# Down projection with tokens on the PSUM partitions, high half of the activation rounded on ScalarE, final transposes removed

A Trainium2 kernel in raw Bass, reviewed for correctness before it was run.

## The reference

~~~python
import numpy as np
import jax
import jax.numpy as jnp
def _softmax(x, axis=-1):
    return jax.nn.softmax(x, axis=axis)
def _gelu(x):
    return jax.nn.gelu(x, approximate=True)
def _silu(x):
    return jax.nn.silu(x)
def _sigmoid(x):
    return jax.nn.sigmoid(x)
def _layernorm(x, axis=-1, eps=1e-05):
    m = jnp.mean(x, axis=axis, keepdims=True)
    v = jnp.var(x, axis=axis, keepdims=True)
    return (x - m) / jnp.sqrt(v + eps)
def _scatter_add(tgt, idx, src, axis=0):
    return tgt.at[idx].add(src)
def _segment_sum(src, seg, n):
    return jax.ops.segment_sum(src, seg, n)
kernel_name = 'mk_flamingo_gated_d1_seqx_r8_158b79'
def setup_inputs(seed: int=0):
    np.random.seed(seed)
    _w = jnp.asarray
    def _rec_inputs():
        import jax
        import jax.numpy as jnp
        _rk = jax.random.key(seed)
        x = -7.109e-05 + 0.9999 * jax.random.normal(jax.random.fold_in(_rk, 1), (4, 256, 256), jnp.float32)
        _lenS = 256 - jax.random.randint(jax.random.fold_in(_rk, 7), (4,), 0, max(1, 256 // 4) + 1, jnp.int32)
        _lenS2 = 256 - jax.random.randint(jax.random.fold_in(_rk, 8), (4,), 0, max(1, 256 // 4) + 1, jnp.int32)
        _ctx_512P = jax.random.normal(jax.random.fold_in(_rk, 11), (4, 16, 64), jnp.float32)
        _ctx_512c = jax.random.dirichlet(jax.random.fold_in(_rk, 511), 0.3 * jnp.ones((16,), jnp.float32), (4, 256))
        _ctx_512t = jnp.einsum('bsk,bkd->bsd', _ctx_512c, _ctx_512P)
        _ctx_512t = _ctx_512t * jax.lax.rsqrt(jnp.mean(jnp.square(_ctx_512t)) + 1e-12) * 0.953939
        ctx_512 = 2.81802e-05 + 1.00001 * (_ctx_512t + 0.3 * jax.random.normal(jax.random.fold_in(_rk, 611), (4, 256, 64), jnp.float32))
        _g = jax.random.normal(jax.random.fold_in(_rk, 9001), (2, 1), jnp.float32)
        _g = jnp.sign(_g) * jnp.maximum(jnp.abs(_g), 1.0) + (_g == 0) * 1.0
        g_xattn = _g[0]
        g_ffn = _g[1]
        return (x, ctx_512, g_xattn, g_ffn)
    x, ctx_512, g_xattn, g_ffn = _rec_inputs()
    def _L0_xattn_setup():
        import jax, jax.numpy as jnp
        import numpy as np
        EPS = 1e-06
        IMAGE_DIMS = 256
        key = jax.random.key(seed)
        k1, k2, k3 = jax.random.split(key, 3)
        B, I, J, D = (16, 256, 256, 64)
        p = jax.random.normal(k1, (B, I, J), dtype=jnp.float32)
        k_v = jax.random.normal(k2, (B, J, D), dtype=jnp.float32)
        W_k = jax.random.normal(k3, (D, D), dtype=jnp.float32) * (1.0 / np.sqrt(D))
        b_k = jnp.zeros((D,), dtype=jnp.float32)
        ln_gamma = jnp.ones((J,), dtype=jnp.float32)
        ln_beta = jnp.zeros((J,), dtype=jnp.float32)
        return {'p': p, 'k_v': k_v, 'W_k': W_k, 'b_k': b_k, 'ln_gamma': ln_gamma, 'ln_beta': ln_beta}
    _L0_xattn_all = _L0_xattn_setup()
    _L0_xattn_in = {k: v for k, v in _L0_xattn_all.items() if k in ('W_k', 'b_k', 'ln_gamma', 'ln_beta')}
    del _L0_xattn_all
    def _L0_ffn_setup():
        import jax, jax.numpy as jnp
        import numpy as np
        N_EXPERTS = 16
        TOP_K = 4
        N_GROUP = 4
        TOPK_GROUP = 2
        NORM_TOPK = True
        ROUTED_SCALE = 2.5
        H = 256
        F_MOE = 128
        F_SHARED = 256
        B, S = (2, 256)
        def _route(hidden, gate_weight, bias):
            T = hidden.shape[0]
            epg = N_EXPERTS // N_GROUP
            logits = hidden @ gate_weight.T
            scores = jax.nn.sigmoid(logits)
            scores_for_choice = scores + bias[None, :]
            grp = scores_for_choice.reshape(T, N_GROUP, epg)
            group_scores = jax.lax.top_k(grp, 2)[0].sum(-1)
            group_idx = jax.lax.top_k(group_scores, TOPK_GROUP)[1]
            group_mask = jax.nn.one_hot(group_idx, N_GROUP, dtype=jnp.bool_).any(1)
            score_mask = jnp.repeat(group_mask, epg, axis=-1)
            masked = jnp.where(score_mask, scores_for_choice, -jnp.inf)
            topk_idx = jax.lax.top_k(masked, TOP_K)[1]
            topk_weight = jnp.take_along_axis(scores, topk_idx, axis=1)
            return (topk_weight, topk_idx)
        def _swiglu(x, gw, uw, dw):
            return jax.nn.silu(x @ gw.T) * (x @ uw.T) @ dw.T
        key = jax.random.key(seed)
        ks = jax.random.split(key, 9)
        std = 0.02
        return {'hidden_states': jax.random.normal(ks[0], (B, S, H), jnp.float32), 'gate_weight': jax.random.normal(ks[1], (N_EXPERTS, H), jnp.float32) * std, 'e_score_correction_bias': jnp.zeros((N_EXPERTS,), jnp.float32), 'gate_w': jax.random.normal(ks[2], (N_EXPERTS, F_MOE, H), jnp.float32) * std, 'up_w': jax.random.normal(ks[3], (N_EXPERTS, F_MOE, H), jnp.float32) * std, 'down_w': jax.random.normal(ks[4], (N_EXPERTS, H, F_MOE), jnp.float32) * std, 'sh_gate_w': jax.random.normal(ks[5], (F_SHARED, H), jnp.float32) * std, 'sh_up_w': jax.random.normal(ks[6], (F_SHARED, H), jnp.float32) * std, 'sh_down_w': jax.random.normal(ks[7], (H, F_SHARED), jnp.float32) * std}
    _L0_ffn_all = _L0_ffn_setup()
    _L0_ffn_in = {k: v for k, v in _L0_ffn_all.items() if k in ('gate_weight', 'e_score_correction_bias', 'gate_w', 'up_w', 'down_w', 'sh_gate_w', 'sh_up_w', 'sh_down_w')}
    del _L0_ffn_all
    return {'x': x, 'ctx_512': ctx_512, 'g_xattn': g_xattn, 'g_ffn': g_ffn, 'L0_xattn_W_k': _L0_xattn_in['W_k'], 'L0_xattn_b_k': _L0_xattn_in['b_k'], 'L0_xattn_ln_gamma': _L0_xattn_in['ln_gamma'], 'L0_xattn_ln_beta': _L0_xattn_in['ln_beta'], 'L0_ffn_gate_weight': _L0_ffn_in['gate_weight'], 'L0_ffn_e_score_correction_bias': _L0_ffn_in['e_score_correction_bias'], 'L0_ffn_gate_w': _L0_ffn_in['gate_w'], 'L0_ffn_up_w': _L0_ffn_in['up_w'], 'L0_ffn_down_w': _L0_ffn_in['down_w'], 'L0_ffn_sh_gate_w': _L0_ffn_in['sh_gate_w'], 'L0_ffn_sh_up_w': _L0_ffn_in['sh_up_w'], 'L0_ffn_sh_down_w': _L0_ffn_in['sh_down_w']}
def reference(x, ctx_512, g_xattn, g_ffn, L0_xattn_W_k, L0_xattn_b_k, L0_xattn_ln_gamma, L0_xattn_ln_beta, L0_ffn_gate_weight, L0_ffn_e_score_correction_bias, L0_ffn_gate_w, L0_ffn_up_w, L0_ffn_down_w, L0_ffn_sh_gate_w, L0_ffn_sh_up_w, L0_ffn_sh_down_w):
    import jax
    import jax.numpy as jnp
    def _L0_xattn_ref(p, k_v, W_k, b_k, ln_gamma, ln_beta):
        import jax, jax.numpy as jnp
        import numpy as np
        EPS = 1e-06
        IMAGE_DIMS = 256
        kv = k_v @ W_k.T + b_k
        out = jnp.einsum('bij,bjd->bid', p, kv)
        scale = IMAGE_DIMS ** (-0.5)
        sim = jnp.einsum('bid,bjd->bij', out, kv) * scale
        mu = jnp.mean(sim, axis=-1, keepdims=True)
        var = jnp.var(sim, axis=-1, keepdims=True)
        sim = (sim - mu) * jax.lax.rsqrt(var + EPS) * ln_gamma + ln_beta
        attn = jax.nn.softmax(sim, axis=-1)
        return attn
    def _L0_ffn_ref(hidden_states, gate_weight, e_score_correction_bias, gate_w, up_w, down_w, sh_gate_w, sh_up_w, sh_down_w):
        import jax, jax.numpy as jnp
        import numpy as np
        N_EXPERTS = 16
        TOP_K = 4
        N_GROUP = 4
        TOPK_GROUP = 2
        NORM_TOPK = True
        ROUTED_SCALE = 2.5
        H = 256
        F_MOE = 128
        F_SHARED = 256
        B, S = (2, 256)
        def _route(hidden, gate_weight, bias):
            T = hidden.shape[0]
            epg = N_EXPERTS // N_GROUP
            logits = hidden @ gate_weight.T
            scores = jax.nn.sigmoid(logits)
            scores_for_choice = scores + bias[None, :]
            grp = scores_for_choice.reshape(T, N_GROUP, epg)
            group_scores = jax.lax.top_k(grp, 2)[0].sum(-1)
            group_idx = jax.lax.top_k(group_scores, TOPK_GROUP)[1]
            group_mask = jax.nn.one_hot(group_idx, N_GROUP, dtype=jnp.bool_).any(1)
            score_mask = jnp.repeat(group_mask, epg, axis=-1)
            masked = jnp.where(score_mask, scores_for_choice, -jnp.inf)
            topk_idx = jax.lax.top_k(masked, TOP_K)[1]
            topk_weight = jnp.take_along_axis(scores, topk_idx, axis=1)
            return (topk_weight, topk_idx)
        def _swiglu(x, gw, uw, dw):
            return jax.nn.silu(x @ gw.T) * (x @ uw.T) @ dw.T
        Bh, Sh, Hh = hidden_states.shape
        hidden = hidden_states.reshape(-1, Hh)
        topk_weight, topk_idx = _route(hidden, gate_weight, e_score_correction_bias)
        if NORM_TOPK:
            topk_weight = topk_weight / (topk_weight.sum(-1, keepdims=True) + 1e-20)
        topk_weight = topk_weight * ROUTED_SCALE
        one_hot = jax.nn.one_hot(topk_idx, N_EXPERTS, dtype=topk_weight.dtype)
        weight_matrix = (one_hot * topk_weight[..., None]).sum(1)
        g = jnp.einsum('th,nfh->ntf', hidden, gate_w)
        u = jnp.einsum('th,nfh->ntf', hidden, up_w)
        act = jax.nn.silu(g) * u
        routed = jnp.einsum('ntf,nhf,tn->th', act, down_w, weight_matrix)
        out = routed + _swiglu(hidden, sh_gate_w, sh_up_w, sh_down_w)
        return out.reshape(Bh, Sh, Hh)
    x = x + jnp.tanh(g_xattn[0]) * _L0_xattn_ref(_layernorm(x, axis=-1), ctx_512, L0_xattn_W_k, L0_xattn_b_k, L0_xattn_ln_gamma, L0_xattn_ln_beta)
    x = x + jnp.tanh(g_ffn[0]) * _L0_ffn_ref(_layernorm(x, axis=-1), L0_ffn_gate_weight, L0_ffn_e_score_correction_bias, L0_ffn_gate_w, L0_ffn_up_w, L0_ffn_down_w, L0_ffn_sh_gate_w, L0_ffn_sh_up_w, L0_ffn_sh_down_w)
    return x
_drawn_inputs = setup_inputs
def setup_inputs(seed=0):
    import zlib
    import numpy as np
    out = dict(_drawn_inputs(seed))
    spreads = {'L0_xattn_b_k': (0.0, 0.8),
     'L0_xattn_ln_gamma': (1.0, 0.6),
     'L0_xattn_ln_beta': (0.0, 0.8),
     'L0_ffn_e_score_correction_bias': (0.0, 0.627)}
    factors = {'ctx_512': 8.0,
     'L0_xattn_W_k': 8.0,
     'L0_ffn_gate_weight': 5.303,
     'L0_ffn_gate_w': 4.044,
     'L0_ffn_up_w': 3.998,
     'L0_ffn_down_w': 3.993,
     'L0_ffn_sh_gate_w': 3.598,
     'L0_ffn_sh_up_w': 3.561,
     'L0_ffn_sh_down_w': 3.559}
    for name, (base, spread) in spreads.items():
        noise = np.random.default_rng([zlib.crc32(name.encode()), seed]).standard_normal(out[name].shape)
        drawn = base * np.exp(spread * noise) if base else spread * noise
        out[name] = jnp.asarray(drawn.astype(out[name].dtype))
    for name, factor in factors.items():
        out[name] = (out[name] * factor).astype(out[name].dtype)
    return out
~~~

## The kernel before

This version passed the check below.

Parts that the change does not touch are left out, as marked.

~~~python
from contextlib import ExitStack
import concourse.bass as bass
from concourse import mybir
F32 = mybir.dt.float32
F32R = mybir.dt.float32r
ALU = mybir.AluOpType
ACT = mybir.ActivationFunctionType
AX = mybir.AxisListType
P = 128
B, S, D = 4, 256, 256
CD = 64
E, FE = 16, 128
FS = 256
GROUPS, TOPK_GROUPS, TOPK = 4, 2, 4
ROUTED_SCALE = 2.5
NT = B * S // P
HALF = 4
HTOK = HALF * P
C = D // P
NSH = FS // P
NF = NSH + E
WCOL = 2 * C * P + D
GU = 2 * C * P
SIM_SCALE = float(D) ** -0.5
LN_EPS, SIM_EPS = 1e-5, 1e-6
PEN = float(2.0 ** 127)
OUT_OF_GROUP = -PEN / 2
WEIGHTED_LAST = (NSH, NSH + 1)
V_GAMMA, V_BETA, V_BIAS, V_GATES = 0, S, 2 * S, 2 * S + E
VROW = 2 * S + E + 2
def build(nc, x, ctxw, vecs, route_w, w_packed, out):
# ... lines 32 to 34 left out
    weight_rows = nc.dram_tensor("weight_rows", (2 * E, HTOK), F32, kind="Internal").ap()
    with ExitStack() as ctx:
        def sb(name, shape, dt=F32):
            return ctx.enter_context(nc.sbuf_tensor(name, shape, dt))
        def sem(name):
            return ctx.enter_context(nc.semaphore(name))
        bank = [ctx.enter_context(nc.psum_tensor(f"bank{i}", [P, 512], F32)) for i in range(8)]
        gate_ps, up_ps = bank[0:2], bank[2:4]
        acc_ps = [bank[4:6], bank[6:8]]
        kv_ps, kvT_ps = bank[4], [bank[5], bank[6], bank[5], bank[5]]
        lnT_ps = [bank[0], bank[1], bank[6], bank[7]]
        qT_ps = [bank[2], bank[3], bank[6], bank[7]]
        sim_ps = [bank[0], bank[1], bank[6], bank[7]]
        hT_ps = [bank[2], bank[3], bank[6], bank[7]]
        logitT_ps, logit_ps = [bank[4], bank[6]], [bank[5], bank[7]]
        first_row_ps = bank[6]
        fin_ps = [bank[4], bank[5], bank[0], bank[1]]
        ident = sb("ident", [P, P])
        before = sb("before", [P, GROUPS, GROUPS])
        zeros = sb("zeros", [P, HTOK], F32R)
        half_neg = sb("half_neg", [P, 2])
        vec = sb("vec", [P, VROW])
        gamma, beta = vec[:, V_GAMMA:V_GAMMA + S], vec[:, V_BETA:V_BETA + S]
        gamma_scaled = sb("gamma_scaled", [P, S])
        gates = sb("gates", [P, 2])
        cw = sb("cw", [CD + 1, B * S + CD])
        gw = sb("gw", [P, C, E])
        gw_parts = sb("gw_parts", [P, C, 2 * E], F32R)
        kv = sb("kv", [P, NT, CD])
# ... lines 64 to 98 left out
        pick_w = sb("pick_w", [P, HALF, E])
        w_sum = sb("w_sum", [P, HALF])
        w_rec = sb("w_rec", [P, HALF])
        w_tok = sb("w_tok", [P, 2, E, HALF])
        w_blk = sb("w_blk", [P, 2, E * HALF])
        w_raw = sb("w_raw", [P, NF, WCOL])
        w_hi, w_lo = sb("w_hi", [P, 2, WCOL], F32R), sb("w_lo", [P, 2, WCOL], F32R)
        w_row = sb("w_row", [P, 2, HTOK])
        silu_g = sb("silu_g", [P, 2, HTOK])
        weighted = sb("weighted", [P, 2, HTOK])
        act_f = sb("act_f", [P, 2, HTOK])
        act_hi, act_lo = sb("act_hi", [P, 2, HTOK], F32R), sb("act_lo", [P, 2, HTOK], F32R)
        ffnT = sb("ffnT", [P, 2, C, HTOK])
        x_in = [sem(f"x_in{b}") for b in range(B)]
        ctxw_in, vec_in, gw_in = sem("ctxw_in"), sem("vec_in"), sem("gw_in")
        w_in = [sem(f"w_in{i}") for i in range(2)]
        row_in = [sem(f"row_in{i}") for i in range(2)]
        rows_out = [sem(f"rows_out{c}") for c in range(2)]
        out_done = sem("out_done")
        ident_ready, consts_ready = sem("ident_ready"), sem("consts_ready")
        gates_ready, zeros_ready, warm_done = sem("gates_ready"), sem("zeros_ready"), sem("warm_done")
        kv_done, kvT_done = sem("kv_done"), sem("kvT_done")
        kv_ready, kvT_ready = sem("kv_ready"), sem("kvT_ready")
        dve_order = sem("dve_order")
        var_ready, rstd_ready = sem("var_ready"), sem("rstd_ready")
        def per_batch(name):
            return [sem(f"{name}{b}") for b in range(B)]
        ln_ready, lnT_done, lnT_ready = per_batch("ln_ready"), per_batch("lnT_done"), per_batch("lnT_ready")
        qT_done, qT_ready = per_batch("qT_done"), per_batch("qT_ready")
# ... lines 128 to 130 left out
        hid_ready, hT_done = per_batch("hid_ready"), per_batch("hT_done")
        hThi_ready, hTlo_ready = per_batch("hThi_ready"), per_batch("hTlo_ready")
        scaled_ready, gamma_ready, shift_ready = sem("scaled_ready"), sem("gamma_ready"), sem("shift_ready")
        gwhi_ready, gwlo_ready = sem("gwhi_ready"), sem("gwlo_ready")
        logitT_done, logitT_ready = sem("logitT_done"), sem("logitT_ready")
        logit_done, route_logit_ready, score_ready = sem("logit_done"), sem("route_logit_ready"), sem("score_ready")
        weights_ready, blk_ready, first_row_done = sem("weights_ready"), sem("blk_ready"), sem("first_row_done")
        hi_gu, hi_d = sem("hi_gu"), sem("hi_d")
        lo_gu, lo_d = sem("lo_gu"), sem("lo_d")
        gate_done, up_done, down_done = sem("gate_done"), sem("up_done"), sem("down_done")
        silu_done, weighted_done = sem("silu_done"), sem("weighted_done")
        act_done, acthi_done, actlo_done = sem("act_done"), sem("acthi_done"), sem("actlo_done")
        ffn0_ready, ffn1_ready = sem("ffn0_ready"), sem("ffn1_ready")
        fin_done, res_ready = sem("fin_done"), sem("res_ready")
        block = ctx.enter_context(nc.Block())
        def tiles(b):
            return (2 * b, 2 * b + 1)
        def batch_cols(b):
            return slice(b % 2 * S, (b % 2 + 1) * S)
        def spans(first):
            return (slice(0, S), slice(S, HTOK)) if first == 2 * NF - 1 else (slice(0, HTOK),)
        def summed(b):
            return NF if b < 2 else 2 * NF + 1
        def each_step(eng, step, between):
            def straight(first, last):
                for k in range(first, last):
                    step(k, k % 2, k)
                    for piece in between.get(k, ()):
                        piece()
            def loop(first, last):
                with eng.Fori(first // 2, last // 2) as j:
                    for s in range(2):
                        step(2 * j + s, s, first)
            straight(0, NF + 2)
            loop(NF + 2, 2 * NF - 2)
            straight(2 * NF - 2, 2 * NF)
        @block.sync
        def _(sp):
# ... lines 169 to 189 left out
            with sp.Fori(ahead // 2, NF // 2) as j:
                for s in range(2):
                    sp.wait_ge(w_in[s], 16 * j)
                    load_slice(2 * j + s, s)
                    sp.wait_ge(act_done, 2 * j + (s + 1 - ahead + NSH))
                    load_row(2 * j + (s + 2 - ahead), s)
            with sp.Fori(NF // 2, NF // 2 + (E - 2 - (NF - ahead)) // 2) as j:
                for s in range(2):
                    sp.wait_ge(act_done, 2 * j + (s + 1 - ahead + NSH))
                    load_row(2 * j + (s + 2 - ahead), s)
            write_rows(1)
            for c in range(2):
                sp.wait_ge(rows_out[c], 32)
            with sp.Fori(E // 2, E) as j:
                for s in range(2):
                    sp.wait_ge(act_done, 2 * j + (s - 1 + 2 * NSH))
                    load_row(2 * j + s, s)
            for b in range(B):
                sp.wait_ge(res_ready, b + 1)
                sp.dma_start(out_v[:, 2 * b:2 * b + 2, :], x1[:, 2 * b:2 * b + 2, :]).then_inc(out_done, 16)
            sp.wait_ge(out_done, 16 * B)
        @block.gpsimd
        def _(pool):
            nc.gpsimd.memset(half_neg[:], -0.5).then_inc(consts_ready, 1)
            nc.gpsimd.memset(ident[:], 0.0).then_inc(ident_ready, 1)
            pool.wait_ge(ident_ready, 1)
            nc.gpsimd.affine_select(out=ident[:], in_=ident[:], compare_op=ALU.not_equal, fill=1.0,
# ... lines 217 to 224 left out
            def root(layer, b):
# ... lines 226 to 228 left out
                nc.gpsimd.tensor_tensor(rstd[:, layer, t], var_eps[:, layer, t], half_neg[:], ALU.pow)\
                  .then_inc(rstd_ready, 1)
            def low(k, n, par, cols, high, done):
                pool.wait_ge(high, k + 1)
                nc.gpsimd.tensor_tensor(w_lo[:, par, cols], w_raw[:, bass.ds(n, 1), cols].rearrange("p o c -> p (o c)"),
                                        w_hi[:, par, cols].bitcast(F32), ALU.subtract).then_inc(done, 1)
            def low_gu(k, n, par):
                low(k, n, par, slice(0, GU), hi_gu, lo_gu)
# ... lines 237 to 253 left out
            pool.wait_ge(scaled_ready, 1)
            nc.gpsimd.tensor_tensor(x1[:, 3, :], prob[:, 3, :], xs[:, 3, :], ALU.add).then_inc(x1_ready[1], 1)
            root(2, 0)
            root(2, 1)
# ... lines 258 to 263 left out
        def _(act):
            act.dma_start(cw[:], ctxw).then_inc(ctxw_in, 16)
            act.dma_start(vec[:], vecs.partition_broadcast(P).rearrange("p o v -> p (o v)")).then_inc(vec_in, 16)
            act.dma_start(gw[:], route_w.rearrange("(c p) e -> p c e", p=P)).then_inc(gw_in, 16)
            def high(n, par, cols, done):
                nc.scalar.copy(w_hi[:, par, cols], w_raw[:, bass.ds(n, 1), cols].rearrange("p o c -> p (o c)"))\
                  .then_inc(done, 1)
            def high_gu(k, n, par, landed, free=True):
                if landed is not None:
                    act.wait_ge(w_in[par], landed)
                if free:
                    act.wait_ge(up_done, k - 1)
                high(n, par, slice(0, GU), hi_gu)
            def high_d(k, n, par, free=True):
                if free:
                    act.wait_ge(down_done, k - 1)
                high(n, par, slice(GU, WCOL), hi_d)
            def kvT_copy(b):
                act.wait_ge(kvT_done, b + 1)
                nc.scalar.copy(kvT[:, b * S:(b + 1) * S], kvT_ps[b][0:CD, batch_cols(b)]).then_inc(kvT_ready, 1)
            def kv_copy(h):
                act.wait_ge(kv_done, h + 1)
                nc.scalar.copy(kv[:, HALF * h:HALF * h + HALF, :].rearrange("p t d -> p (t d)"),
                               kv_ps[:, 0:HALF * CD]).then_inc(kv_ready, 1)
            def ln_copy(b):
                act.wait_ge(lnT_done[b], 1)
                nc.scalar.copy(lnT[:, b, :, :].rearrange("p c t -> p (c t)"), lnT_ps[b][:, :])\
                  .then_inc(lnT_ready[b], 1)
            def q_copy(b):
                act.wait_ge(qT_done[b], 1)
                nc.scalar.copy(qT[:, b, :], qT_ps[b][0:CD, 0:S]).then_inc(qT_ready[b], 1)
            def softmax_exp(b):
                act.wait_ge(max_ready[b], 1)
                for t in tiles(b):
                    nc.scalar.activation(prob[:, t, :], logit[:, t, :], ACT.Exp, bias=neg_max[:, t:t + 1],
                                         accum_out=exp_sum[:, t:t + 1]).then_inc(exp_ready[b], 1)
            def hidden_high(b):
                act.wait_ge(hT_done[b], 1)
                nc.scalar.copy(hT_hi[:, b // 2, :, b % 2 * S:(b % 2 + 1) * S],
                               hT_ps[b][:, :].rearrange("p (c t) -> p c t", c=C)).then_inc(hThi_ready[b], 1)
            def logitT_copy(h):
                act.wait_ge(logitT_done, h + 1)
                nc.scalar.copy(logitT[:, h, :], logitT_ps[h][0:2 * E, :]).then_inc(logitT_ready, 1)
            def logit_exp(h):
                act.wait_ge(route_logit_ready, h + 1)
                nc.scalar.activation(inv_score[:, h, :, :], route_logit[:, h, :, :], ACT.Exp, scale=-1.0)\
                  .then_inc(score_ready, 1)
            def step(k, par, first):
                act.wait_ge(gate_done, k + 1)
                if first >= 2:
                    act.wait_ge(act_done, k - 1)
                nc.scalar.activation(silu_g[:, par, :], gate_ps[par][:, :], ACT.Silu).then_inc(silu_done, 1)
                if first in table_change:
                    table_change[first]()
                base = 0 if first + 2 < NF else NF
                if first + 2 < 2 * NF:
                    high_gu(k + 2, k + (2 - base), par, None if base else 8 * (k + (2 - par)) + 16)
                base = 0 if first + 1 < NF else NF
                if first + 1 < 2 * NF:
                    high_d(k + 1, k + (1 - base), 1 - par, first >= 1)
            def ffn_copy(b):
                act.wait_ge(down_done, summed(b))
                nc.scalar.copy(ffnT[:, b // 2, 0, batch_cols(b)], acc_ps[b // 2][0][:, batch_cols(b)])\
                  .then_inc(ffn0_ready, 1)
            table_change = {6: lambda: (softmax_exp(2), softmax_exp(3)), 15: lambda: logit_exp(1)}
            kv_copy(0)
            kvT_copy(0)
            kvT_copy(1)
            act.wait_ge(vec_in, 16)
            nc.scalar.activation(gates[:], vec[:, V_GATES:V_GATES + 2], ACT.Tanh).then_inc(gates_ready, 1)
            nc.scalar.activation(gamma_scaled[:], gamma, ACT.Copy, scale=SIM_SCALE).then_inc(gamma_ready, 1)
            act.wait_ge(gw_in, 16)
            nc.scalar.copy(gw_parts[:, :, 0:E], gw[:]).then_inc(gwhi_ready, 1)
            ln_copy(0)
            ln_copy(1)
            q_copy(0)
            high_gu(0, 0, 0, 16, False)
            q_copy(1)
            act.wait_ge(shift_ready, 1)
            for t in range(HALF, NT):
                nc.scalar.activation(ln[:, t, :], xs[:, t, :], ACT.Identity, scale=rstd[:, 0, t:t + 1],
# ... lines 345 to 353 left out
            q_copy(3)
            act.wait_ge(scale_ready[1], 1)
            nc.scalar.activation(prob[:, 3, :], prob[:, 3, :], ACT.Copy, scale=attn_scale[:, 3:4])\
              .then_inc(scaled_ready, 1)
            high_d(0, 0, 0, False)
            high_gu(1, 1, 1, 16, False)
            hidden_high(0)
            hidden_high(1)
            logitT_copy(0)
            logit_exp(0)
            each_step(act, step, {
                12: [lambda: hidden_high(2), lambda: hidden_high(3)],
                13: [lambda: logitT_copy(1)],
                NF: [lambda: ffn_copy(0), lambda: ffn_copy(1)],
            })
            ffn_copy(2)
            ffn_copy(3)
        @block.vector
        def _(dve):
            order = [0]
            def mark(ins):
                order[0] += 1
                ins.then_inc(dve_order, 1)
                return order[0]
            def link(ins):
                dve.wait_ge(dve_order, mark(ins))
            def mean_var(layer, b, source, scale2, eps):
                marks = [mark(nc.vector.bn_stats(stats[:, layer, t, :], source(t))) for t in tiles(b)]
                for t, stats_done in zip(tiles(b), marks):
                    dve.wait_ge(dve_order, stats_done)
                    ins = nc.vector.bn_aggr(meanvar[:, layer, t, :], stats[:, layer, t, :])
                link(ins)
                ts = slice(2 * b, 2 * b + 2)
                nc.vector.tensor_scalar(var_eps[:, layer, ts], meanvar[:, layer, ts, 1], scale2, eps,
                                        ALU.mult, ALU.add).then_inc(var_ready, 1)
            def normalise(layer, b, n_root, source, dst, ready):
                dve.wait_ge(rstd_ready, n_root)
                for t in tiles(b):
                    nc.vector.tensor_scalar(dst[:, t, :], source[:, t, :], meanvar[:, layer, t, 0:1],
                                            rstd[:, layer, t:t + 1], ALU.subtract, ALU.mult).then_inc(ready[b], 1)
            def x_stats(b):
                dve.wait_ge(x_in[b], 16)
# ... lines 396 to 401 left out
            def sim_centre(b):
                for t in tiles(b):
                    nc.vector.scalar_tensor_tensor(centred[:, t, :], sim_of(b, t), meanvar[:, 1, t, 0:1], gamma_scaled[:],
                                                   ALU.subtract, ALU.mult).then_inc(sim_read[b], 1)
            def sim_logits(b, n_root):
                dve.wait_ge(rstd_ready, n_root)
# ... lines 408 to 421 left out
            def residual(b, ts=None):
                dve.wait_ge(scale_ready[b], 1)
                for t in ts or tiles(b):
                    nc.vector.scalar_tensor_tensor(x1[:, t, :], prob[:, t, :], attn_scale[:, t:t + 1], xs[:, t, :],
                                                   ALU.mult, ALU.add).then_inc(x1_ready[b], 1)
            def x1_stats(b):
                dve.wait_ge(x1_ready[b], 2)
# ... lines 429 to 435 left out
            def step(k, par, first):
                dve.wait_ge(silu_done, k + 1)
                gated = silu_g
                late = first in WEIGHTED_LAST
# ... lines 440 to 447 left out
                if first >= 2:
                    dve.wait_ge(actlo_done, k - 1)
                for toks in spans(first):
                    ins = nc.vector.tensor_tensor(act_f[:, par, toks], up_ps[par][:, toks], gated[:, par, toks],
                                                  ALU.mult)
                    if not late:
                        ins.then_inc(act_done, 1)
                if late:
                    link(ins)
                    if first == NSH:
                        dve.wait_ge(first_row_done, 1)
                        row = first_row_ps[:, :]
                    else:
                        dve.wait_ge(row_in[par], 16)
                        row = w_row[:, par, :]
                    ins = nc.vector.tensor_tensor(act_f[:, par, :], act_f[:, par, :], row, ALU.mult)
                    ins.then_inc(act_done, 1)
                if first >= 2:
                    dve.wait_ge(down_done, k - 1)
                for s, toks in enumerate(spans(first)):
                    dve.wait_ge(act_done, k + (s + 1))
                    nc.vector.tensor_copy(act_hi[:, par, toks], act_f[:, par, toks]).then_inc(acthi_done, 1)
                for s, toks in enumerate(spans(first)):
                    dve.wait_ge(acthi_done, k + (s + 1))
                    nc.vector.tensor_tensor(act_lo[:, par, toks], act_f[:, par, toks],
                                            act_hi[:, par, toks].bitcast(F32), ALU.subtract).then_inc(actlo_done, 1)
            member = choice[:].rearrange("p t (g m) -> p (t g) m", g=GROUPS)
            def add_logits(h):
                dve.wait_ge(logit_done, h + 1)
                both = logit_ps[h][:, 0:HALF * 2 * E].rearrange("p (t r e) -> p t e r", r=2, e=E)
                nc.vector.tensor_reduce(route_logit[:, h, :, :], both, AX.X, ALU.add).then_inc(route_logit_ready, 1)
            def score_groups(h):
                dve.wait_ge(score_ready, h + 1)
                bias = vec[:, V_BIAS:V_BIAS + E].unsqueeze(1).to_broadcast([P, HALF, E])
                link(nc.vector.tensor_scalar(inv_score[:, h], inv_score[:, h], 1.0, None, ALU.add))
                link(nc.vector.reciprocal(score[:, HALF * h:HALF * h + HALF, :], inv_score[:, h]))
                link(nc.vector.tensor_tensor(choice[:], score[:, HALF * h:HALF * h + HALF, :], bias, ALU.add))
                nc.vector.tensor_tensor(pairs[:, :, 0:3], member[:, :, 0:3], member[:, :, 1:4], ALU.add)
                nc.vector.tensor_tensor(pairs[:, :, 3:5], member[:, :, 0:2], member[:, :, 2:4], ALU.add)
                link(nc.vector.tensor_tensor(pairs[:, :, 5:6], member[:, :, 0:1], member[:, :, 3:4], ALU.add))
                link(nc.vector.tensor_reduce(gscore[:].rearrange("p t g -> p (t g)"), pairs[:], AX.X, ALU.max))
            def rank_groups():
                def grid(a):
                    return a.rearrange("p t (g h) -> p t g h", g=GROUPS)
                other = gscore[:].unsqueeze(2).to_broadcast([P, HALF, GROUPS, GROUPS])
                own = gscore[:].unsqueeze(3).to_broadcast([P, HALF, GROUPS, GROUPS])
# ... lines 494 to 511 left out
            def pick_experts(h):
                link(nc.vector.tensor_tensor(picked[:], masked[:], replaced[:], ALU.not_equal))
                link(nc.vector.tensor_tensor(pick_w[:], picked[:], score[:, HALF * h:HALF * h + HALF, :], ALU.mult))
                link(nc.vector.tensor_reduce(w_sum[:], pick_w[:], AX.X, ALU.add))
                link(nc.vector.tensor_scalar(w_sum[:], w_sum[:], 1.0 / ROUTED_SCALE, 1e-20 / ROUTED_SCALE,
                                             ALU.mult, ALU.add))
                link(nc.vector.reciprocal(w_rec[:], w_sum[:]))
                ins = nc.vector.tensor_tensor(w_tok[:, h, :, :].rearrange("p e t -> p t e"), pick_w[:],
                                              w_rec[:].unsqueeze(2).to_broadcast([P, HALF, E]), ALU.mult)
                ins.then_inc(weights_ready, 1)
                dve.wait_ge(weights_ready, h + 1)
                nc.vector.transpose(w_blk[:, h, :], w_tok[:, h, :, :].rearrange("p e t -> p (e t)"))\
                  .then_inc(blk_ready, 1)
            def ffn_copy(b):
                dve.wait_ge(down_done, summed(b))
                nc.vector.tensor_copy(ffnT[:, b // 2, 1, batch_cols(b)], acc_ps[b // 2][1][:, batch_cols(b)])\
                  .then_inc(ffn1_ready, 1)
            def result(b):
                dve.wait_ge(fin_done, b + 1)
                own = x1[:, 2 * b:2 * b + 2, :].rearrange("p t d -> p (t d)")
                nc.vector.scalar_tensor_tensor(own, fin_ps[b][:, :], gates[:, 1:2], own, ALU.mult, ALU.add)\
                  .then_inc(res_ready, 1)
            nc.vector.memset(zeros[:].bitcast(F32), 0.0).then_inc(zeros_ready, 1)
            x_stats(0)
            x_stats(1)
            normalise(0, 0, 1, xs, ln, ln_ready)
            normalise(0, 1, 2, xs, ln, ln_ready)
            x_stats(2)
            x_stats(3)
            dve.wait_ge(gamma_ready, 1)
            sim_stats(0)
            dve.wait_ge(rstd_ready, 4)
            nc.vector.scalar_tensor_tensor(shift[:], meanvar[:, 0, HALF:NT, 0], -1.0, rstd[:, 0, HALF:NT],
                                           ALU.mult, ALU.mult).then_inc(shift_ready, 1)
            sim_centre(0)
            sim_logits(0, 5)
# ... lines 548 to 566 left out
            each_step(dve, step, {
                0: [rank_groups, mask_groups],
                1: [lambda: pick_experts(0)],
                2: [lambda: sim_stats(3), lambda: sim_centre(3)],
                4: [lambda: sim_logits(2, 9)],
                5: [lambda: sim_logits(3, 10)],
                7: [lambda: attention_scale(2), lambda: residual(2)],
                8: [lambda: x1_stats(2)],
                9: [lambda: attention_scale(3), lambda: residual(3)],
                10: [lambda: x1_stats(3)],
                11: [lambda: normalise(2, 2, 11, x1, hid, hid_ready), lambda: normalise(2, 3, 12, x1, hid, hid_ready)],
                12: [lambda: hidden_low(2), lambda: hidden_low(3)],
                14: [lambda: add_logits(1)],
                15: [lambda: score_groups(1), rank_groups],
                16: [mask_groups],
                17: [lambda: pick_experts(1)],
                NF: [lambda: ffn_copy(0), lambda: ffn_copy(1)],
                NF + 1: [lambda: result(0), lambda: result(1)],
            })
            ffn_copy(2)
            ffn_copy(3)
            result(2)
            result(3)
        @block.tensor
        def _(pe):
            wk = cw[:, B * S:B * S + CD]
            def project(h):
                for t in range(HALF):
                    positions = slice((HALF * h + t) * P, (HALF * h + t + 1) * P)
                    last = nc.tensor.matmul(kv_ps[:, t * CD:(t + 1) * CD], cw[:, positions], wk,
                                            start=True, stop=True)
                last.then_inc(kv_done, 1)
            def project_transposed(b):
                nc.tensor.matmul(kvT_ps[b][0:CD, batch_cols(b)], wk, cw[:, b * S:(b + 1) * S], start=True, stop=True)\
                  .then_inc(kvT_done, 1)
            def transposes(b, dst, source, ready, done):
                for i, t in enumerate(tiles(b)):
                    pe.wait_ge(ready[b], i + 1)
                    for c in range(C):
                        last = nc.tensor.transpose(dst[b][:, c * S + i * P:c * S + (i + 1) * P],
                                                   source[:, t, c * P:(c + 1) * P], ident[:])
                last.then_inc(done[b], 1)
            def query(b):
                pe.wait_ge(lnT_ready[b], 1)
                pe.wait_ge(kv_ready, b // 2 + 1)
                for c in range(C):
                    last = nc.tensor.matmul(qT_ps[b][0:CD, 0:S], kv[:, 2 * b + c, :], lnT[:, b, c, :],
                                            start=(c == 0), stop=(c == C - 1))
                last.then_inc(qT_done[b], 1)
            def similarity(b):
                pe.wait_ge(qT_ready[b], 1)
                pe.wait_ge(kvT_ready, b + 1)
                for i in range(2):
                    last = nc.tensor.matmul(sim_ps[b][:, i * S:(i + 1) * S], qT[:, b, i * P:(i + 1) * P],
                                            kvT[:, b * S:(b + 1) * S], start=True, stop=True)
                last.then_inc(sim_done[b], 1)
            def hidden(b):
                pe.wait_ge(sim_read[b], 2)
                transposes(b, hT_ps, hid, hid_ready, hT_done)
            def route(h):
# ... lines 627 to 635 left out
                for i, (c, m) in enumerate(moving):
# ... lines 637 to 639 left out
                    last = nc.tensor.matmul(logitT_ps[h][0:2 * E, :], gw_parts[:, c, :], m[:, h, c, :],
                                            start=(i == 0), stop=(i == len(moving) - 1))
                last.then_inc(logitT_done, 1)
            def route_back(h):
                pe.wait_ge(logitT_ready, h + 1)
                for t in range(HALF):
                    last = nc.tensor.transpose(logit_ps[h][:, t * 2 * E:(t + 1) * 2 * E],
                                               logitT[:, h, t * P:(t + 1) * P], ident[0:2 * E, 0:2 * E])
                last.then_inc(logit_done, 1)
            def first_row():
                pe.wait_ge(weights_ready, 1)
                pe.wait_ge(sim_read[2], 2)
                for t in range(HALF):
                    last = nc.tensor.transpose(first_row_ps[:, t * P:(t + 1) * P],
                                               w_tok[:, 0, 0, t:t + 1].to_broadcast([P, P]), ident[:])
                last.then_inc(first_row_done, 1)
            def product(k, dst, w0, moving, par, midway=None):
                parts = [(w_hi, c, m) for c in range(C) for m in moving[c]]
                parts += [(w_lo, c, moving[c][0]) for c in range(C)]
# ... lines 659 to 666 left out
            def first_gate(b):
# ... lines 668 to 677 left out
                return last
            def gate_up(k, par, half, first):
                pe.wait_ge(hi_gu, k + 1)
                moving = [(hT_hi[:, half, c, :], hT_lo[:, half, c, :]) for c in range(C)]
                if first >= 2:
                    pe.wait_ge(silu_done, k - 1)
                if first == 0:
                    first_gate(1).then_inc(gate_done, 1)
                    route_back(0)
                else:
                    midway = first_row if first == NSH + 1 else None
                    product(k, gate_ps[par][:, :], 0, moving, par, midway).then_inc(gate_done, 1)
                if first >= 2:
                    pe.wait_ge(act_done, k - 1)
                product(k, up_ps[par][:, :], C * P, moving, par).then_inc(up_done, 1)
            def down(k, par, half, start, token_spans=spans(0)):
                pe.wait_ge(hi_d, k + 1)
                pe.wait_ge(lo_d, k + 1)
                for s, toks in enumerate(token_spans):
                    pe.wait_ge(acthi_done, k + (s + 1))
                    for i, (w, m) in enumerate(((w_hi, act_hi), (w_lo, act_hi), (w_hi, act_lo))):
                        if m is act_lo:
                            pe.wait_ge(actlo_done, k + (s + 1))
                        for c in range(C):
                            cols = slice(GU + c * P, GU + (c + 1) * P)
                            last = nc.tensor.matmul(acc_ps[half][c][:, toks], w[:, par, cols], m[:, par, toks],
                                                    start=start and i == 0, stop=i == 2, skip_group_check=True)
                    last.then_inc(down_done, 1)
            def step(k, par, first):
                gate_up(k, par, int(first >= NF), first)
                if first == 1:
                    pe.wait_ge(score_ready, 1)
                if first == NF + 1:
                    pe.wait_ge(score_ready, 2)
                if first >= 1:
                    down(k - 1, 1 - par, int(first - 1 >= NF), first - 1 in (0, NF))
            def finish(b):
                copied = 2 if b < 2 else b + 1
                pe.wait_ge(ffn0_ready, copied)
                pe.wait_ge(ffn1_ready, copied)
                if b >= 2:
                    pe.wait_ge(silu_done, 2 * NF - 3 + b)
                for i in range(2):
                    for c in range(C):
                        tok = slice((b % 2 * 2 + i) * P, (b % 2 * 2 + i + 1) * P)
                        last = nc.tensor.transpose(fin_ps[b][:, i * D + c * P:i * D + (c + 1) * P],
                                                   ffnT[:, b // 2, c, tok], ident[:])
                last.then_inc(fin_done, 1)
            def keep_warm(n):
                for i in range(n):
                    last = nc.tensor.matmul(bank[5][:, :], zeros[:, 0:P], zeros[:], start=True, stop=True)
                last.then_inc(warm_done, 1)
            pe.wait_ge(zeros_ready, 1)
            keep_warm(10)
            pe.wait_ge(ctxw_in, 16)
            project(0)
            project_transposed(0)
            project_transposed(1)
            pe.wait_ge(ident_ready, 2)
            transposes(0, lnT_ps, ln, ln_ready, lnT_done)
# ... lines 738 to 749 left out
                query(b)
            for b in (2, 3):
                similarity(b)
            keep_warm(6)
            hidden(0)
            hidden(1)
            first_gate(0)
            route(0)
            each_step(pe, step, {
                12: [lambda: hidden(2), lambda: hidden(3)],
                13: [lambda: route(1)],
                14: [lambda: route_back(1)],
                NF + 1: [lambda: finish(0), lambda: finish(1)],
            })
            down(2 * NF - 1, 1, 1, False, spans(2 * NF - 1))
            finish(2)
            finish(3)
def kernel(x, ctx_512, g_xattn, g_ffn, L0_xattn_W_k, L0_xattn_b_k, L0_xattn_ln_gamma, L0_xattn_ln_beta,
           L0_ffn_gate_weight, L0_ffn_e_score_correction_bias, L0_ffn_gate_w, L0_ffn_up_w, L0_ffn_down_w,
           L0_ffn_sh_gate_w, L0_ffn_sh_up_w, L0_ffn_sh_down_w):
    import numpy as np
    import concourse.bacc as bacc
    from concourse.bass_utils import run_bass_kernel_spmd as run
    def arr(a):
        return np.asarray(a)
    def slices(gate, up, down):
        n = gate.shape[0]
        parts = [w.transpose(0, 2, 1).reshape(n, C, P, P).transpose(0, 2, 1, 3).reshape(n, P, C * P)
                 for w in (gate, up)]
        return np.concatenate(parts + [down.transpose(0, 2, 1)], axis=2)
    tokens = B * S
    ctxT = arr(ctx_512).reshape(tokens, CD).T
# ... lines 782 to 795 left out
    args = [nc.dram_tensor(k, v.shape, F32, kind="ExternalInput").ap() for k, v in arrays.items()]
    out = nc.dram_tensor("out", (tokens, D), F32, kind="ExternalOutput").ap()
# ... lines 798 to 801 left out
~~~

## The change

The down projection swaps its operands: activations become the stationary side and the 256-column weight slice the moving side, so each FFN sum lands in PSUM with tokens on partitions, already in the layout of `x1`. That removes `ffnT`, its copies, the closing transposes and their semaphores, and `result` adds straight from the accumulator banks. The rounding copy into `act_hi` moves from VectorE to ScalarE to relieve VectorE in each step.

~~~diff
--- before.py
+++ after.py
@@ -47,9 +47,8 @@
         sim_ps = [bank[0], bank[1], bank[6], bank[7]]
         hT_ps = [bank[2], bank[3], bank[6], bank[7]]
         logitT_ps, logit_ps = [bank[4], bank[6]], [bank[5], bank[7]]
         first_row_ps = bank[6]
-        fin_ps = [bank[4], bank[5], bank[0], bank[1]]
         ident = sb("ident", [P, P])
         before = sb("before", [P, GROUPS, GROUPS])
         zeros = sb("zeros", [P, HTOK], F32R)
         half_neg = sb("half_neg", [P, 2])
@@ -107,9 +106,8 @@
         silu_g = sb("silu_g", [P, 2, HTOK])
         weighted = sb("weighted", [P, 2, HTOK])
         act_f = sb("act_f", [P, 2, HTOK])
         act_hi, act_lo = sb("act_hi", [P, 2, HTOK], F32R), sb("act_lo", [P, 2, HTOK], F32R)
-        ffnT = sb("ffnT", [P, 2, C, HTOK])
         x_in = [sem(f"x_in{b}") for b in range(B)]
         ctxw_in, vec_in, gw_in = sem("ctxw_in"), sem("vec_in"), sem("gw_in")
         w_in = [sem(f"w_in{i}") for i in range(2)]
         row_in = [sem(f"row_in{i}") for i in range(2)]
@@ -139,19 +137,18 @@
         lo_gu, lo_d = sem("lo_gu"), sem("lo_d")
         gate_done, up_done, down_done = sem("gate_done"), sem("up_done"), sem("down_done")
         silu_done, weighted_done = sem("silu_done"), sem("weighted_done")
         act_done, acthi_done, actlo_done = sem("act_done"), sem("acthi_done"), sem("actlo_done")
-        ffn0_ready, ffn1_ready = sem("ffn0_ready"), sem("ffn1_ready")
-        fin_done, res_ready = sem("fin_done"), sem("res_ready")
+        res_ready = sem("res_ready")
         block = ctx.enter_context(nc.Block())
         def tiles(b):
             return (2 * b, 2 * b + 1)
         def batch_cols(b):
             return slice(b % 2 * S, (b % 2 + 1) * S)
         def spans(first):
             return (slice(0, S), slice(S, HTOK)) if first == 2 * NF - 1 else (slice(0, HTOK),)
         def summed(b):
-            return NF if b < 2 else 2 * NF + 1
+            return NF if b < 2 else 2 * NF - 2 + b
         def each_step(eng, step, between):
             def straight(first, last):
                 for k in range(first, last):
                     step(k, k % 2, k)
@@ -317,15 +314,16 @@
                     table_change[first]()
                 base = 0 if first + 2 < NF else NF
                 if first + 2 < 2 * NF:
                     high_gu(k + 2, k + (2 - base), par, None if base else 8 * (k + (2 - par)) + 16)
+                if first >= 2:
+                    act.wait_ge(down_done, k - 1)
+                for s, toks in enumerate(spans(first)):
+                    act.wait_ge(act_done, k + (s + 1))
+                    nc.scalar.copy(act_hi[:, par, toks], act_f[:, par, toks]).then_inc(acthi_done, 1)
                 base = 0 if first + 1 < NF else NF
                 if first + 1 < 2 * NF:
                     high_d(k + 1, k + (1 - base), 1 - par, first >= 1)
-            def ffn_copy(b):
-                act.wait_ge(down_done, summed(b))
-                nc.scalar.copy(ffnT[:, b // 2, 0, batch_cols(b)], acc_ps[b // 2][0][:, batch_cols(b)])\
-                  .then_inc(ffn0_ready, 1)
             table_change = {6: lambda: (softmax_exp(2), softmax_exp(3)), 15: lambda: logit_exp(1)}
             kv_copy(0)
             kvT_copy(0)
             kvT_copy(1)
@@ -363,12 +361,9 @@
             logit_exp(0)
             each_step(act, step, {
                 12: [lambda: hidden_high(2), lambda: hidden_high(3)],
                 13: [lambda: logitT_copy(1)],
-                NF: [lambda: ffn_copy(0), lambda: ffn_copy(1)],
             })
-            ffn_copy(2)
-            ffn_copy(3)
         @block.vector
         def _(dve):
             order = [0]
             def mark(ins):
@@ -464,11 +459,8 @@
                     ins.then_inc(act_done, 1)
                 if first >= 2:
                     dve.wait_ge(down_done, k - 1)
                 for s, toks in enumerate(spans(first)):
-                    dve.wait_ge(act_done, k + (s + 1))
-                    nc.vector.tensor_copy(act_hi[:, par, toks], act_f[:, par, toks]).then_inc(acthi_done, 1)
-                for s, toks in enumerate(spans(first)):
                     dve.wait_ge(acthi_done, k + (s + 1))
                     nc.vector.tensor_tensor(act_lo[:, par, toks], act_f[:, par, toks],
                                             act_hi[:, par, toks].bitcast(F32), ALU.subtract).then_inc(actlo_done, 1)
             member = choice[:].rearrange("p t (g m) -> p (t g) m", g=GROUPS)
@@ -521,16 +513,12 @@
                 ins.then_inc(weights_ready, 1)
                 dve.wait_ge(weights_ready, h + 1)
                 nc.vector.transpose(w_blk[:, h, :], w_tok[:, h, :, :].rearrange("p e t -> p (e t)"))\
                   .then_inc(blk_ready, 1)
-            def ffn_copy(b):
+            def result(b):
                 dve.wait_ge(down_done, summed(b))
-                nc.vector.tensor_copy(ffnT[:, b // 2, 1, batch_cols(b)], acc_ps[b // 2][1][:, batch_cols(b)])\
-                  .then_inc(ffn1_ready, 1)
-            def result(b):
-                dve.wait_ge(fin_done, b + 1)
                 own = x1[:, 2 * b:2 * b + 2, :].rearrange("p t d -> p (t d)")
-                nc.vector.scalar_tensor_tensor(own, fin_ps[b][:, :], gates[:, 1:2], own, ALU.mult, ALU.add)\
+                nc.vector.scalar_tensor_tensor(own, acc_ps[b // 2][b % 2][:, :], gates[:, 1:2], own, ALU.mult, ALU.add)\
                   .then_inc(res_ready, 1)
             nc.vector.memset(zeros[:].bitcast(F32), 0.0).then_inc(zeros_ready, 1)
             x_stats(0)
             x_stats(1)
@@ -579,13 +567,10 @@
                 14: [lambda: add_logits(1)],
                 15: [lambda: score_groups(1), rank_groups],
                 16: [mask_groups],
                 17: [lambda: pick_experts(1)],
-                NF: [lambda: ffn_copy(0), lambda: ffn_copy(1)],
-                NF + 1: [lambda: result(0), lambda: result(1)],
+                NF: [lambda: result(0), lambda: result(1)],
             })
-            ffn_copy(2)
-            ffn_copy(3)
             result(2)
             result(3)
         @block.tensor
         def _(pe):
@@ -697,12 +682,12 @@
                     pe.wait_ge(acthi_done, k + (s + 1))
                     for i, (w, m) in enumerate(((w_hi, act_hi), (w_lo, act_hi), (w_hi, act_lo))):
                         if m is act_lo:
                             pe.wait_ge(actlo_done, k + (s + 1))
-                        for c in range(C):
-                            cols = slice(GU + c * P, GU + (c + 1) * P)
-                            last = nc.tensor.matmul(acc_ps[half][c][:, toks], w[:, par, cols], m[:, par, toks],
-                                                    start=start and i == 0, stop=i == 2, skip_group_check=True)
+                        for t in range(toks.start // P, toks.stop // P):
+                            dst = acc_ps[half][t // 2][:, t % 2 * D:(t % 2 + 1) * D]
+                            last = nc.tensor.matmul(dst, m[:, par, t * P:(t + 1) * P], w[:, par, GU:WCOL],
+                                                    start=start and i == 0 and t % 2 == 0, stop=i == 2, skip_group_check=True)
                     last.then_inc(down_done, 1)
             def step(k, par, first):
                 gate_up(k, par, int(first >= NF), first)
                 if first == 1:
@@ -710,20 +695,8 @@
                 if first == NF + 1:
                     pe.wait_ge(score_ready, 2)
                 if first >= 1:
                     down(k - 1, 1 - par, int(first - 1 >= NF), first - 1 in (0, NF))
-            def finish(b):
-                copied = 2 if b < 2 else b + 1
-                pe.wait_ge(ffn0_ready, copied)
-                pe.wait_ge(ffn1_ready, copied)
-                if b >= 2:
-                    pe.wait_ge(silu_done, 2 * NF - 3 + b)
-                for i in range(2):
-                    for c in range(C):
-                        tok = slice((b % 2 * 2 + i) * P, (b % 2 * 2 + i + 1) * P)
-                        last = nc.tensor.transpose(fin_ps[b][:, i * D + c * P:i * D + (c + 1) * P],
-                                                   ffnT[:, b // 2, c, tok], ident[:])
-                last.then_inc(fin_done, 1)
             def keep_warm(n):
                 for i in range(n):
                     last = nc.tensor.matmul(bank[5][:, :], zeros[:, 0:P], zeros[:], start=True, stop=True)
                 last.then_inc(warm_done, 1)
@@ -758,13 +731,10 @@
             each_step(pe, step, {
                 12: [lambda: hidden(2), lambda: hidden(3)],
                 13: [lambda: route(1)],
                 14: [lambda: route_back(1)],
-                NF + 1: [lambda: finish(0), lambda: finish(1)],
             })
             down(2 * NF - 1, 1, 1, False, spans(2 * NF - 1))
-            finish(2)
-            finish(3)
 def kernel(x, ctx_512, g_xattn, g_ffn, L0_xattn_W_k, L0_xattn_b_k, L0_xattn_ln_gamma, L0_xattn_ln_beta,
            L0_ffn_gate_weight, L0_ffn_e_score_correction_bias, L0_ffn_gate_w, L0_ffn_up_w, L0_ffn_down_w,
            L0_ffn_sh_gate_w, L0_ffn_sh_up_w, L0_ffn_sh_down_w):
     import numpy as np
~~~

## The check

The check is the build for the chip, then a run in the instruction-level simulator with its race detector on. The run must end, and the outputs must be finite and agree with the reference within bounds. The ways it can end:

A. it passes
B. a data race: two accesses to the same memory (SBUF, PSUM or DRAM) that nothing orders, a PSUM bank conflict among them
C. a semaphore race: a wait that different increments can meet, or an increment or clear that is not ordered with a wait and can change what the wait sees
D. deadlock or hang: instructions wait on each other for ever, whether the build finds the cycle, the simulator stops, or the run times out
E. NaN or inf turns up in an output or on the way
F. wrong values: finite, but they differ from the reference by more than the check allows
G. a read of memory that was never written or still holds another tile's data, or an access out of bounds
H. the build refuses the kernel: no space, an operand or instruction that the hardware rules do not allow, or a check of the builder such as low-precision accumulation
I. the chip stops the program with an error

## The review, before the run

**Layout.** `m[:, par, t * P:(t + 1) * P]` is [f, 128 tokens] and `w[:, par, GU:WCOL]` is [f, 256]. The output is therefore [token, d], 256 fp32, half a bank. Tile t goes to `acc_ps[half][t // 2]`, columns `t % 2 * D`. `result(b)` reads `acc_ps[b // 2][b % 2]` against `x1[:, 2 * b:2 * b + 2, :]`, which has the same (t d) order. Both operands stay F32R, and the three split products are the same.

**Written bits.** Two token tiles share a bank, and `start` is set only for i == 0 and even t. The Trainium skill's PSUM page says that the first flagged matmul clears the bits of the whole 2 KiB bank over the quadrants it writes. Tile t = 0 covers all four quadrants. Tile t = 1 then finds its bits clear and overwrites whatever the routing logits left there. No later start hits the bank: `start` is true only for steps 0 and NF. A start on both tiles would also have worked in this order, since t = 1 would clear t = 0's bits before i = 1 and lose a product; the code avoids that loss by flagging only the even tile.

**Bank reuse.** Banks 4 and 5 are first accumulated after `pe.wait_ge(score_ready, 1)`, and banks 6 and 7 after `score_ready` 2. Both waits follow the logit reads. After down(17) nothing writes banks 4 and 5, so `result(0)` and `result(1)` after VectorE step 18 are safe.

**Tail counts.** Downs 0 to 34 give 35. The two spans of down(35) give 36 and 37. `summed` gives 18, 18, 36, 37. Span 0 covers t = 0, 1 (bank 6) and span 1 covers t = 2, 3 (bank 7). `result(2)` thus reads bank 6 while PE writes bank 7, with no collision.

**act_f.** ScalarE reads it after `act_done` k+1. VectorE rewrites that buffer at k+2 after `actlo_done` k+1, whose producer waited on `acthi_done` k+1. In the late steps only the second multiply increments `act_done`.

**act_hi.** ScalarE waits `down_done` k-1. down(k-2) itself waited for `actlo_done` k-1, so both the PE reads and VectorE's read are closed. `act_lo` needs no direct `act_done` wait, because `acthi_done` carries it. `acthi_done` has one producer, with 37 increments including two in the last step.

**Deadlock.** ScalarE step k now does silu(k), high_gu(k+2), act_hi(k), high_d(k+1).
- high_gu(k+2) needs up(k). act_hi(k) needs VectorE's product k, which needs silu(k) and up(k). high_d(k+1) needs down(k-1), which needs act_hi(k-1). None of these waits on something later in ScalarE's queue.
- Step 2: the product waits for `first_row`, issued inside PE's gate(3). That gate needs high_gu(3) from ScalarE step 1 and its low half, so it does not need ScalarE past act_hi(2).
- Step 6: `softmax_exp` needs VectorE pieces 4 and 5, which precede VectorE step 6.
- Step 15: `logit_exp(1)` needs VectorE piece 14, PE piece 14 and ScalarE piece 13, all earlier.
- Pieces 12 and 13 (hidden copies, logit copy) form the same forward chain.
- Weight slices: SP's `act_done` wait before slice k+2 asks for k+4-ahead. That is met here: the second loop's trip count, `(ahead - 4) // 2`, is at least 1 only for an `ahead` of at least 6.

**Least trust.** GpSimd's step body is not shown. low_d(k+1) now waits indirectly for VectorE's product k. If GpSimd made `weighted` for step k after that low_d, or issued a root at a later step than VectorE needs it, a cycle would close. VectorE's visible row handling and the two-step spacing of the statistics make either unlikely.

**Build and numerics.** A ScalarE copy into F32R is already used for `w_hi`. The VectorE result has one PSUM input, as before. Every accumulator column is written, so no uninitialised read appears.

A 89%, B 2%, C 1%, D 4%, E 0.5%, F 2%, G 0.5%, H 1%, I 0%.

Forecast: A

## The result

The version passed the check. It also gave the right result on a Trainium2 chip.

## Which parts matter

Each of these was run through the same check:

- the change without its part at lines 143 to 153 (from `ffn0_ready, ffn1_ready = sem("ffn0_ready"), sem("ffn1_ready")`) of the kernel before: passed the check

## Why

**Two token tiles in one bank.** Each output tile is 256 fp32 columns, so two tiles share one PSUM bank. On the steps that open an accumulation, `start=start and i == 0 and t % 2 == 0` flags only the first tile of each pair. That flag clears the written bits of the whole bank. The odd tile then finds its bits clear and overwrites whatever stale data its columns held.

The loop order is i outside, t inside, so every later product adds. A flag on every tile would have broken it. Tile 1's flag would clear tile 0's bits, and tile 0's i == 1 product would overwrite its i == 0 product (not run).

**Layout of the result.** Tile t lands in `acc_ps[half][t // 2]` at columns `t % 2 * D`. `result(b)` reads `acc_ps[b // 2][b % 2]` against `x1[:, 2 * b:2 * b + 2, :]`, so both sides run over the same token tile and then the same feature. Stationary and moving operands have changed places, but each element still sums the same three split products.

**Tail counts.** Downs 0 to 34 raise `down_done` to 35, and the two spans of the last down raise it to 36 and 37. In the old layout each span wrote part of both banks, so a reader had to wait for 37. Now span 0 writes only bank 6 and span 1 only bank 7. `2 * NF - 2 + b` gives 36 for b = 2 and 37 for b = 3.

The run with the old lines 143 to 153 kept also passed. There both results wait for 37, which is later than batch 2 needs but safe. The new formula is therefore an earlier start for `result(2)`, not a repair. A count of 35 for b = 2 would have let VectorE read bank 6 while the last down still wrote it (not run).

**First half.** `result(0)` and `result(1)` wait for 18, which means downs 0 to 17. From down(NF) on, which PE issues in step NF + 1, the downs write banks 6 and 7, so banks 4 and 5 are idle when VectorE reads them.

**The moved copy.**
- ScalarE reads `act_f` after `act.wait_ge(act_done, k + (s + 1))`.
- VectorE forms `act_lo` after `dve.wait_ge(acthi_done, k + (s + 1))`. That wait also covers its own earlier write of `act_f`.
- ScalarE rewrites an `act_hi` slot after `act.wait_ge(down_done, k - 1)`. Down k-2 had itself waited for `actlo_done` k-1, so the matmul reads and the VectorE read of that slot are both over.
- VectorE rewrites `act_f` after `actlo_done` k-1, which lies behind the ScalarE read.

**Order on ScalarE.** Within step k the queue holds silu(k), high_gu(k+2), act_hi(k), high_d(k+1). act_hi(k) waits for product k, whose silu stands earlier in the same queue.

Step 2 is the tight one: its product waits for `first_row`, which sits inside the gate of step 3. That gate needs high_gu(3), issued in ScalarE step 1, so the chain runs forward. With a lookahead of one step instead of two, and high_gu(3) behind act_hi(2), ScalarE would wait on work that needs its own later instruction (not run).

**What is not settled.** Only the one part was left out and run. The other arguments rest on reading and on the whole version passing. The GpSimd step body is not shown, so its place in the chain is known only from the passes.

## On a chip

A simulator pass by itself is no proof for a chip. The Trainium skill's PSUM page says that the written bits an earlier kernel left in PSUM persist on the core, and the code's flagged first matmuls clear them in the accumulator banks. The version also gave the right result on a Trainium2 chip, which shows that run only.

## The review in hindsight

The forecast was right. The deciding steps were the tail count (18, 18, 36, 37 against one bank per span) and the ScalarE order walked through step 2, where the two-step lookahead of high_gu keeps the chain forward. The run that kept the old `summed` passed and fits that account, since it only waits longer.

There is one real flaw. The review says "A start on both tiles would also have worked in this order, since t = 1 would clear t = 0's bits before i = 1 and lose a product". The second half contradicts the first: losing a product means wrong sums, so flagging both tiles would not have worked. The reading of the actual line, with the flag on the even tile only, was correct, and the forecast did not depend on the slip.

## What to carry to other kernels

When a matmul's operands swap roles, redo the bank map: which tiles now share a bank, which single matmul clears its written bits, and which bank each partial step of the last trip writes. The Trainium skill's PSUM page says that a flagged matmul clears the bits of its whole bank over the quadrants it writes, so where several accumulation groups are open together in one bank and the same quadrants, check that the flag stands on the first matmul issued there and on no other, that this matmul covers every quadrant the other groups write, and that the groups use disjoint columns. When a copy moves to another engine, list that engine's queue step by step, special first and last steps included, and check that nothing the copy's producer chain waits for sits behind the copy.
